# A change to a kernel

A Trainium2 kernel in Tile for eight cores. Each change is traced through the code before it is run; then its result is given, and at the end why.

## The inputs

From the reference program:

~~~python
kernel_name = 'mk_sandwich_d1_jaxref_r8_681cf9'
_drawn_inputs = setup_float32
def setup_float32(seed: int=0):
    np.random.seed(seed)
    _w = jnp.asarray
    def _L0_attn_setup():
        import jax, jax.numpy as jnp
        import numpy as np
        H = 16
        NB = 64
        NH = 6
        key = jax.random.key(0)
        k = jax.random.split(key, 6)
        E = 128
        B, S = (2, 256)
        return {'x': jax.random.normal(k[0], (B, S, E), jnp.float32), 'Wq': jax.random.normal(k[1], (E, E), jnp.float32) * E ** (-0.5), 'bq': jax.random.normal(k[2], (E,), jnp.float32) * 0.02, 'Wv': jax.random.normal(k[3], (E, E), jnp.float32) * E ** (-0.5), 'bv': jax.random.normal(k[4], (E,), jnp.float32) * 0.02, 'hyperplanes': jax.random.normal(k[5], (E // H + 1, NH), jnp.float32)}
    _L0_attn_in = _L0_attn_setup()
    def _L0_ffn_setup():
        import jax, jax.numpy as jnp
        import numpy as np
        D_IN, D_HID = (128, 512)
        def _ternary(key, shape):
            return jax.random.randint(key, shape, -1, 2).astype(jnp.float32)
        def _tlin(x, w, s):
            return jnp.einsum('bsi,oi->bso', x, w) * s
        key = jax.random.key(0)
        ks = jax.random.split(key, 12)
        inv = lambda fan: 1.0 / np.sqrt(fan).astype(np.float32)
        return {'x': jax.random.normal(ks[0], (4, 256, D_IN), dtype=jnp.float32), 'w1_w': _ternary(ks[1], (D_HID, D_IN)), 'w1_s': jax.random.uniform(ks[2], (D_HID,), dtype=jnp.float32) * inv(D_IN), 'w2_w': _ternary(ks[3], (D_HID, D_IN)), 'w2_s': jax.random.uniform(ks[4], (D_HID,), dtype=jnp.float32) * inv(D_IN), 'h1_w': _ternary(ks[5], (D_HID, D_HID)), 'h1_s': jax.random.uniform(ks[6], (D_HID,), dtype=jnp.float32) * inv(D_HID), 'h2_w': _ternary(ks[7], (D_HID, D_HID)), 'h2_s': jax.random.uniform(ks[8], (D_HID,), dtype=jnp.float32) * inv(D_HID), 'w3_w': _ternary(ks[9], (D_IN, D_HID)), 'w3_s': jax.random.uniform(ks[10], (D_IN,), dtype=jnp.float32) * inv(D_HID)}
    _L0_ffn_in = _L0_ffn_setup()
    _d = {'L0_attn_x': _L0_attn_in['x'], 'L0_attn_Wq': _L0_attn_in['Wq'], 'L0_attn_bq': _L0_attn_in['bq'], 'L0_attn_Wv': _L0_attn_in['Wv'], 'L0_attn_bv': _L0_attn_in['bv'], 'L0_attn_hyperplanes': _L0_attn_in['hyperplanes'], 'L0_ffn_w1_w': _L0_ffn_in['w1_w'], 'L0_ffn_w1_s': _L0_ffn_in['w1_s'], 'L0_ffn_w2_w': _L0_ffn_in['w2_w'], 'L0_ffn_w2_s': _L0_ffn_in['w2_s'], 'L0_ffn_h1_w': _L0_ffn_in['h1_w'], 'L0_ffn_h1_s': _L0_ffn_in['h1_s'], 'L0_ffn_h2_w': _L0_ffn_in['h2_w'], 'L0_ffn_h2_s': _L0_ffn_in['h2_s'], 'L0_ffn_w3_w': _L0_ffn_in['w3_w'], 'L0_ffn_w3_s': _L0_ffn_in['w3_s']}
    _x0 = _d['L0_attn_x']
    _d['L0_attn_x'] = jax.random.normal(jax.random.fold_in(jax.random.key(0), 1), (16, 512, 128), dtype=_x0.dtype)
    del _x0
    return _d
def setup_float32(seed=0):
    import zlib
    import numpy as np
    out = dict(_drawn_inputs(seed))
    spreads = {}
    factors = {'L0_attn_bv': 3.199}
    for name, (base, spread) in spreads.items():
        noise = np.random.default_rng([zlib.crc32(name.encode()), seed]).standard_normal(out[name].shape)
        drawn = base * np.exp(spread * noise) if base else spread * noise
        out[name] = jnp.asarray(drawn.astype(out[name].dtype))
    for name, factor in factors.items():
        out[name] = (out[name] * factor).astype(out[name].dtype)
    return out
def setup_inputs():
    return {k: jnp.asarray(v).astype(jnp.bfloat16) for k, v in setup_float32(0).items()}
~~~

## The kernel

This version passes the check below.

~~~python
import math
from concourse import mybir
import concourse.bass as bass
ALU = mybir.AluOpType
AF = mybir.ActivationFunctionType
AX = mybir.AxisListType
BF = mybir.dt.bfloat16
F32 = mybir.dt.float32
NB_ = 2
NT = 4
NH = 16
EPS = 1e-5
REC_LO, REC_HI = 1e-31, 1e31
BETA = math.sqrt(62.0 / math.sqrt(128.0))
def input_shard_spec():
    return {"L0_attn_x": (("core_a", "core_b", "hbm"), None, None)}
def kernel(tc, ins, outs):
    nc = tc.nc
    x_in = ins["L0_attn_x"]
    out = outs[0]
    from contextlib import ExitStack
    with ExitStack() as st:
        cp = st.enter_context(tc.sbuf_pool(name="const", bufs=1))
        wp = st.enter_context(tc.sbuf_pool(name="work", bufs=2))
        pp = st.enter_context(tc.psum_pool(name="ps", bufs=1))
        dp = st.enter_context(tc.tile_pool(name="dram", bufs=1, space=bass.MemoryType.DRAM))
        arm_on = []
        def psS(dt=F32):
            if arm_on:
                return psM(dt)
            return pp.tile([128, 512 if dt == F32 else 1024], dt, name="s", bufs=7)
        def psM(dt=F32):
            return pp.tile([128, 512 if dt == F32 else 1024], dt, name="m", bufs=1)
        nc.scalar.preload_act_table_set("natural_log_exp_and_others")
        x_sb = cp.tile([128, NB_, NT, 128], BF, name="x_sb")
        wqv = cp.tile([128, 2, 128], BF, name="wqv")
        nc.sync.dma_start(out=x_sb[:, 0], in_=x_in[0, :, :].rearrange("(p i) e -> p i e", i=NT))
        nc.scalar.dma_start(out=wqv[:, 0], in_=ins["L0_attn_Wq"][:, :])
        nc.sync.dma_start(out=wqv[:, 1], in_=ins["L0_attn_Wv"][:, :])
        hyp = cp.tile([9, 6], BF, name="hyp")
        bqc = cp.tile([128, 1], BF, name="bqc")
        bvB = cp.tile([128, 128], BF, name="bvB")
        nc.scalar.dma_start(out=hyp[:], in_=ins["L0_attn_hyperplanes"][:, :])
        nc.sync.dma_start(out=bqc[:], in_=ins["L0_attn_bq"][:].unsqueeze(1))
        nc.sync.dma_start(out=x_sb[:, 1], in_=x_in[1, :, :].rearrange("(p i) e -> p i e", i=NT))
        nc.sync.dma_start(out=bvB[:], in_=ins["L0_attn_bv"][:].partition_broadcast(128))
        ident = cp.tile([128, 128], BF, name="ident")
        nc.gpsimd.memset(ident[:], 0.0)
        nc.gpsimd.affine_select(out=ident[:], in_=ident[:], compare_op=ALU.not_equal, fill=1.0, base=0,
                                pattern=[[-1, 128]], channel_multiplier=1)
        id4 = ident[:].rearrange("p (r k) -> p r k", r=4)
        idg = ident[:].rearrange("p (d g r) -> p g r d", g=4, r=4)
        ones = cp.tile([128, 128], BF, name="ones")
        nc.vector.memset(ones[:], 1.0)
        x_w = cp.tile([128, 512], BF, name="x_w")
        nc.vector.memset(x_w[:], 0.0)
        cst = cp.tile([128, 8], F32, name="cst")
        for col, val in ((0, EPS), (1, math.log(BETA)), (2, 0.0), (3, -0.5)):
            nc.vector.memset(cst[:, col:col + 1], val)
        cmat = cp.tile([128, 128], BF, name="cmat")
        nc.vector.tensor_scalar(cmat[:], ident[:], -1.0 / 128.0, None, ALU.add)
        SelL = cp.tile([128, 2, 4, 4, 32], BF, name="SelL")
        SelR = cp.tile([128, 2, 4, 4, 32], BF, name="SelR")
        selm = cp.tile([16, 4, 4, 32], BF, name="selm")
        w6 = cp.tile([128, 6], BF, name="w6")
        Vp = cp.tile([128, NB_ * 4, NT, 4, 32], BF, name="Vp")
        Vf = Vp[:].rearrange("p g t r k -> p (g t r) k")
        bm = cp.tile([128, 16], BF, name="bm")
        HB = cp.tile([128, 16, 6], BF, name="HB")
        pw = cp.tile([96, 16], BF, name="pw")
        thr = cp.tile([96, 1], F32, name="thr")
        bq = cp.tile([128, 1], F32, name="bq")
        lones = cp.tile([128, 1], F32, name="lones")
        mk8 = cp.tile([8, 4], BF, name="mk8")
        hmask = cp.tile([128, 1], F32, name="hmask")
        selbv = cp.tile([128, 8, 4, 9], BF, name="selbv")
        wh = cp.tile([128, 256], BF, name="wh")
        wl = cp.tile([128, 128], BF, name="wl")
        rep8 = cp.tile([8, 8, 16], BF, name="rep8")
        perm = cp.tile([128, 8, 16], BF, name="perm")
        hrep = cp.tile([9, 16, 6], BF, name="hrep")
        O = cp.tile([128, NB_ * NT, 128], F32, name="O")
        x1 = cp.tile([128, NB_ * NT, 128], F32, name="x1")
        rec_all = cp.tile([128, NB_ * 4, NT, 4], F32, name="rec_all")
        BB = cp.tile([128, NB_ * NH, 512], BF, name="BB")
        BT = cp.tile([128, NB_ * 4, NT, 4], F32, name="BT")
        flag = cp.tile([1, 1], mybir.dt.int32, name="flag")
        def consts_0():
            nc.vector.tensor_scalar(cmat[:], ident[:], -1.0 / 128.0, None, ALU.add)
            with nc.allow_low_precision(reason="one nonzero term"):
                nc.vector.tensor_reduce(out=bm[:], in_=ident[:].rearrange("p (d h) -> p h d", d=8), axis=AX.X, op=ALU.add)
            nc.vector.tensor_reduce(out=lones[:], in_=id4[:, :, 24:25], axis=AX.XY, op=ALU.add)
            nc.vector.tensor_reduce(out=hmask[:], in_=id4[:, :, 0:8], axis=AX.XY, op=ALU.add)
            nc.vector.tensor_scalar(hmask[:], hmask[:], 1.0 / 62.0, None, ALU.mult)
            nc.vector.tensor_tensor(mk8[:], ident[0:8, 0:4], ident[0:8, 4:8], ALU.add)
            nc.vector.tensor_copy(perm[:], ident[:].rearrange("p (h d) -> p d h", d=8))
            nc.vector.tensor_copy(rep8[:], ident[0:8, 0:8].unsqueeze(2).to_broadcast([8, 8, 16]))
            for n in range(6):
                nc.vector.memset(w6[:, n:n + 1], float(2 ** n))
            nc.gpsimd.memset(SelL[:], 0.0)
            pwt = cp.tile([96, 16, 6], BF, name="pwt")
            nc.gpsimd.tensor_tensor(pwt[:], ident[0:96, 0:96].rearrange("p (h n) -> p h n", n=6),
                                    w6[0:96].unsqueeze(1).to_broadcast([96, 16, 6]), ALU.mult)
            for c in (0, 1):
                nc.gpsimd.tensor_copy(SelL[:, 0, :, :, 8 * c:8 * c + 8], idg)
            nc.gpsimd.tensor_copy(SelL[:, 1, :, :, 16:24], idg)
            nc.gpsimd.memset(SelR[:], 0.0)
            for c in (0, 2):
                nc.gpsimd.tensor_copy(SelR[:, 0, :, :, 8 * c:8 * c + 8], idg)
            nc.gpsimd.tensor_copy(SelR[:, 1, :, :, 8:16], idg)
            nc.gpsimd.memset(selm[:], 0.0)
            nc.gpsimd.tensor_copy(selm[:, :, :, 24], ident[0:16, 0:16].rearrange("p (g r) -> p g r", g=4))
            nc.gpsimd.memset(one_row[:], 1.0)
            init_ones(0)
            init_ones(1)
            nc.gpsimd.memset(Vf[:, 0:64], 0.0)
            nc.gpsimd.memset(Vf[:, 0:64, 8:9], 1.0)
            return pwt
        def warm(n):
            ps = psM()
            for _ in range(n):
                nc.tensor.matmul(ps[:], lhsT=ones[:], rhs=x_w[:], start=True, stop=True)
        def consts_w():
            tp = psS(BF)
            for j in range(2):
                nc.tensor.transpose(tp[:, 128 * j:128 * j + 128], wqv[:, j], ident[:])
            wT = wp.tile([128, 256], BF, name="wT", bufs=1)
            nc.scalar.copy(wT[:, 0:128].rearrange("p (d h) -> p d h", d=8), tp[:, 0:128].rearrange("p (h d) -> p d h", d=8))
            nc.vector.tensor_copy(wT[:, 128:256], tp[:, 128:256])
            yield
            ps = psS()
            nc.tensor.matmul(ps[:, 0:256], lhsT=cmat[:], rhs=wT[:], start=True, stop=True)
            nc.scalar.copy(wh[:], ps[:, 0:256])
            yield
            nc.vector.tensor_tensor(wl[:], ps[:, 0:128], wh[:, 0:128], ALU.subtract)
        def consts_a():
            nc.vector.tensor_copy(hrep[:], hyp[:].unsqueeze(1).to_broadcast([9, 16, 6]))
            ps = psS()
            nc.tensor.matmul(ps[:, 0:6], lhsT=rep8[:].rearrange("p d h -> p (d h)"), rhs=hyp[0:8, :],
                             start=True, stop=True, skip_group_check=True)
            nc.tensor.matmul(ps[0:96, 6:7], lhsT=hrep[:].rearrange("p h n -> p (h n)"), rhs=ident[0:9, 8:9],
                             start=True, stop=True, skip_group_check=True)
            nc.vector.tensor_tensor(HB[:], bm[:].unsqueeze(2).to_broadcast([128, 16, 6]),
                                    ps[:, 0:6].unsqueeze(1).to_broadcast([128, 16, 6]), ALU.mult)
            nc.tensor.matmul(ps[:, 8:9], lhsT=perm[:].rearrange("p d h -> p (d h)"), rhs=bqc[:], start=True, stop=True, skip_group_check=True)
            nc.vector.tensor_scalar(bq[:], ps[:, 8:9], BETA, None, ALU.mult)
            nc.vector.tensor_scalar(thr[:], ps[0:96, 6:7], -BETA, None, ALU.mult)
        def consts_b():
            sb4 = selbv[:, 0:4, :, 0:8]
            nc.gpsimd.tensor_tensor(sb4, bvB[:].rearrange("p (g r d) -> p g r d", g=4, r=4),
                                    id4[:, :, 8:9].unsqueeze(1).to_broadcast([128, 4, 4, 8]), ALU.mult)
            nc.gpsimd.tensor_tensor(sb4, sb4, id4[:, :, 0:8].unsqueeze(1).to_broadcast([128, 4, 4, 8]), ALU.add)
            nc.gpsimd.tensor_copy(selbv[:, 0:4, :, 8], id4[:, :, 8].unsqueeze(1).to_broadcast([128, 4, 4]))
            nc.gpsimd.memset(Vf[:, 64:], 0.0)
            nc.gpsimd.memset(Vf[:, 64:, 8:9], 1.0)
        def layernorm_stats(src, nt, name, bias_col, use_pool=False):
            mv = wp.tile([128, nt, 2], F32, name=name + "mv")
            stt = wp.tile([128, nt, 6], F32, name=name + "st")
            for i in range(nt):
                nc.vector.bn_stats(stt[:, i], src(i))
            for i in range(nt):
                nc.vector.bn_aggr(mv[:, i], stt[:, i])
            rs = wp.tile([128, nt], F32, name=name + "rs")
            if use_pool:
                ve = wp.tile([128, nt], F32, name=name + "ve")
                nc.gpsimd.tensor_scalar(ve[:], mv[:, :, 1], EPS, None, ALU.add)
                nc.gpsimd.tensor_tensor(rs[:], ve[:], cst[:, 3:4].to_broadcast([128, nt]), ALU.pow)
            else:
                ln = wp.tile([128, nt], F32, name=name + "ln")
                nc.scalar.activation(ln[:], mv[:, :, 1], AF.Ln, bias=cst[:, 0:1])
                nc.scalar.activation(rs[:], ln[:], AF.Exp, bias=cst[:, bias_col:bias_col + 1], scale=-0.5)
            return mv, rs
        st_b = [dict(L=[None] * 4, R=[None] * 4, H=[None] * 4) for _ in range(NB_)]
        bk_dram = [dp.tile([16, 512], BF, name="bkd%d" % b) for b in range(NB_)]
        La = cp.tile([128, 4 * NB_, 512], BF, name="La")
        Lt = [La[:, 4 * b:4 * b + 4] for b in range(NB_)]
        Ra = cp.tile([128, 4 * NB_, 512], BF, name="Ra")
        Rt = [Ra[:, 4 * b:4 * b + 4] for b in range(NB_)]
        Ha = cp.tile([128, 4 * NB_, 512], BF, name="Ha")
        Ht = [Ha[:, 4 * b:4 * b + 4] for b in range(NB_)]
        one_row = cp.tile([16, 512], BF, name="one_row")
        dL = [dp.tile([32, 16, 512], BF, name="dL%d" % b) for b in range(NB_)]
        dR = [dp.tile([32, 16, 512], BF, name="dR%d" % b) for b in range(NB_)]
        dH = [dp.tile([32, 16, 512], BF, name="dH%d" % b) for b in range(NB_)]
        def evac_L(b, g, ps):
            nc.scalar.activation(Lt[b][:, g], ps[:], AF.Identity, bias=lones[:])
            nc.gpsimd.tensor_scalar(Ht[b][:, g], Lt[b][:, g], hmask[:], None, ALU.mult)
        def st_rows(dst, lo, src):
            nc.sync.dma_start(out=dst[lo:lo + 8].rearrange("d h f -> (d h) f"), in_=src[:])
        def ld_rows(t, n, src, g0):
            for r in range(4):
                nc.sync.dma_start(out=t[32 * r:32 * r + n, g0:4], in_=src[:].rearrange("k (g r) f -> r k g f", r=4)[r, :, g0:4])
        def init_ones(b):
            nc.sync.dma_start(out=dL[b][24], in_=one_row[:])
            for t, lo in ((dL[b], 25), (dR[b], 25), (dH[b], 8)):
                nc.sync.dma_start(out=t[lo:32].rearrange("k h f -> h k f"), in_=x_w[0:16, :].unsqueeze(1).to_broadcast([16, 32 - lo, 512]))
        def mm_R(b, g, ps):
            S = st_b[b]
            nc.tensor.matmul(ps[:], lhsT=SelR[:, 0, g].rearrange("p r k -> p (r k)"), rhs=S["HI"][:], start=True, stop=False)
            nc.tensor.matmul(ps[:], lhsT=SelR[:, 1, g].rearrange("p r k -> p (r k)"), rhs=S["LO"][:], start=False, stop=False)
        def end_R(b, g, ps):
            nc.tensor.matmul(ps[:], lhsT=selm[:, g].rearrange("p r k -> p (r k)"), rhs=st_b[b]["mrow"][:], start=False, stop=True)
            nc.scalar.copy(Rt[b][:, g], ps[:])
        def prep(b):
            S = st_b[b]
            first = b == 0
            tp = psS(BF)
            for i in range(NT):
                nc.tensor.transpose(tp[:, 128 * i:128 * i + 128], x_sb[:, b, i], ident[:])
            xT = wp.tile([128, 512], BF, name="xT")
            nc.scalar.copy(xT[:], tp[:, 0:512])
            mv, rs = layernorm_stats(lambda i: x_sb[:, b, i], NT, "l1", 1)
            yield
            rs8 = wp.tile([128, 8], BF, name="rs8")
            nc.vector.tensor_copy(rs8[:, 0:4], rs[:])
            nc.vector.tensor_tensor(rs8[:, 4:8], rs[:], rs8[:, 0:4], ALU.subtract)
            rt = psS(BF)
            nc.tensor.transpose(rt[0:8, 0:128], rs8[:], ident[:])
            zr = wp.tile([8, NT, 128], BF, name="zr")
            nc.vector.tensor_tensor(zr[:], mk8[:].unsqueeze(2).to_broadcast([8, NT, 128]),
                                    rt[0:8, 0:128].unsqueeze(1).to_broadcast([8, NT, 128]), ALU.mult)
            yield
            pr = psS()
            nc.tensor.matmul(pr[:], lhsT=wh[:, 0:128], rhs=xT[:], start=True, stop=False)
            nc.tensor.matmul(pr[:], lhsT=wl[:], rhs=xT[:], start=False, stop=True)
            rb_ps = psS()
            nc.tensor.matmul(rb_ps[:], lhsT=ones[0:8, :], rhs=zr[:].rearrange("p t e -> p (t e)"), start=True, stop=True)
            prs = wp.tile([128, 512], F32, name="prs", bufs=1)
            nc.scalar.copy(prs[:], pr[:])
            yield
            Pf = wp.tile([128, 512], F32, name="Pf", bufs=1)
            nc.vector.tensor_tensor(Pf[:], prs[:], rb_ps[:], ALU.mult)
            HI = cp.tile([128, 512], BF, name="HI%d" % b)
            LO = cp.tile([128, 512], BF, name="LO%d" % b)
            S["HI"], S["LO"] = HI, LO
            nc.scalar.activation(HI[:], Pf[:], AF.Identity, bias=bq[:])
            yield
            nc.vector.scalar_tensor_tensor(LO[:], Pf[:], bq[:], HI[:], ALU.add, ALU.subtract)
            bp = psS()
            nc.tensor.matmul(bp[0:96, :], lhsT=HB[:].rearrange("p h n -> p (h n)"), rhs=HI[:], start=True, stop=False)
            if first:
                Lps = psS()
                nc.tensor.matmul(Lps[:], lhsT=SelL[:, 0, 0].rearrange("p r k -> p (r k)"), rhs=HI[:], start=True, stop=False)
            nc.tensor.matmul(bp[0:96, :], lhsT=HB[:].rearrange("p h n -> p (h n)"), rhs=LO[:], start=False, stop=True)
            if first:
                nc.tensor.matmul(Lps[:], lhsT=SelL[:, 1, 0].rearrange("p r k -> p (r k)"), rhs=LO[:], start=False, stop=True)
            pm = wp.tile([128, 2], F32, name="pm")
            nc.vector.tensor_reduce(out=pm[:, 0:1], in_=HI[:], axis=AX.X, op=ALU.max)
            g0 = 1 if first else 0
            st_rows(dL[b], 0, HI)
            st_rows(dL[b], 8, HI)
            st_rows(dL[b], 16, LO)
            ld_rows(Lt[b], 32, dL[b], g0)
            hd = wp.tile([128, 512], BF, name="hd", bufs=1)
            nc.gpsimd.tensor_scalar(hd[:], HI[:], 1.0 / 62.0, 1.0, ALU.mult, ALU.mult)
            st_rows(dH[b], 0, hd)
            ld_rows(Ht[b], 32, dH[b], g0)
            if first:
                evac_L(b, 0, Lps)
            sq = wp.tile([128, 512], BF, name="sq", bufs=1)
            nc.gpsimd.tensor_tensor(sq[:], HI[:], HI[:], ALU.mult)
            yield
            bits = wp.tile([96, 512], BF, name="bits")
            nc.vector.tensor_scalar(bits[:], bp[0:96, :], thr[:], None, ALU.is_ge)
            nc.vector.tensor_reduce(out=pm[:, 1:2], in_=HI[:], axis=AX.X, op=ALU.min)
            Bb = BB[:, NH * b:NH * b + NH]
            S["Bb"] = Bb
            def bcast(hs):
                for h in hs:
                    ps = psS()
                    nc.tensor.matmul(ps[:], lhsT=pw[:, h:h + 1].to_broadcast([96, 128]), rhs=bits[:], start=True, stop=True)
                    nc.scalar.copy(Bb[:, h], ps[:])
            if first:
                bcast((0, 1))
            bt_ps = psS()
            for i in range(NT):
                nc.tensor.matmul(bt_ps[:, 16 * i:16 * i + 16], lhsT=bits[:, 128 * i:128 * i + 128], rhs=pw[:], start=(i == 0), stop=(i == 3), skip_group_check=True)
            nc.vector.tensor_copy(BT[:, 4 * b:4 * b + 4], bt_ps[:, 0:64].rearrange("p (t g r) -> p g t r", t=4, g=4))
            yield
            c1 = wp.tile([128, 512], BF, name="c1", bufs=1)
            c2 = wp.tile([128, 512], BF, name="c2", bufs=1)
            nc.vector.tensor_scalar(c1[:], HI[:], pm[:, 0:1], None, ALU.mult)
            nc.vector.tensor_scalar(c2[:], HI[:], pm[:, 1:2], None, ALU.mult)
            nc.vector.tensor_tensor(c1[:], c1[:], c2[:], ALU.max)
            bk = psS()
            nc.tensor.matmul(bk[0:16, :], lhsT=pw[:], rhs=bits[:], start=True, stop=True)
            bkr = wp.tile([16, 512], BF, name="bkr")
            nc.scalar.copy(bkr[:], bk[0:16, :])
            nc.sync.dma_start(out=bk_dram[b][:], in_=bkr[:])
            for g in range(1 if first else 0, 4):
                nc.sync.dma_start(out=Bb[:, 4 * g:4 * g + 4], in_=bk_dram[b][4 * g:4 * g + 4, :].partition_broadcast(128))
            if first:
                bcast((2, 3))
            st_rows(dR[b], 0, HI)
            st_rows(dR[b], 8, LO)
            st_rows(dR[b], 16, HI)
            yield
            es = psS()
            ct = psS(BF)
            for i in range(NT):
                nc.tensor.transpose(ct[:, 128 * i:128 * i + 128], c1[:, 128 * i:128 * i + 128], ident[:])
            for i in range(NT):
                nc.tensor.matmul(es[:, 16 * i:16 * i + 16], lhsT=sq[:, 128 * i:128 * i + 128], rhs=bm[:], start=(i == 0), stop=(i == 3), skip_group_check=True)
            em = wp.tile([128, NT * 16], F32, name="em")
            em3 = em[:].rearrange("p (t h) -> p t h", t=4)
            nc.vector.tensor_reduce(out=em3, in_=ct[:, 0:512].rearrange("p (t d h) -> p t h d", t=4, d=8), axis=AX.X, op=ALU.max)
            nc.vector.tensor_tensor(em[:], em[:], es[:, 0:64], ALU.max)
            mn = wp.tile([128, NT, 16], BF, name="mn")
            nc.vector.tensor_scalar(mn[:].rearrange("p t h -> p (t h)"), em[:], -63.0 / 62.0, -5.0, ALU.mult, ALU.add)
            yield
            if first:
                Rps = psS()
                mm_R(b, 0, Rps)
            set_mrow(b, lambda i: mn[:, i])
            if first:
                end_R(b, 0, Rps)
            nc.sync.dma_start(out=dR[b][24], in_=S["mrow"][:])
            ld_rows(Rt[b], 32, dR[b], g0)
            yield
            vps = psS()
            for i in range(NT):
                nc.tensor.matmul(vps[:, 128 * i:128 * i + 128], lhsT=xT[:, 128 * i:128 * i + 128], rhs=wh[:, 128:256], start=(i == 0), stop=(i == 3), skip_group_check=True)
            rsv = wp.tile([128, NT], F32, name="rsv")
            nc.gpsimd.tensor_scalar(rsv[:], rs[:], 1.0 / BETA, 1.0, ALU.mult, ALU.mult)
            for i in range(NT):
                nc.scalar.activation(Vp[:, 4 * b:4 * b + 4, i, :, 0:8], vps[:, 128 * i:128 * i + 128].rearrange("p (g r d) -> p g r d", g=4, r=4), AF.Copy, scale=rsv[:, i:i + 1])
            yield
        def set_mrow(b, cols):
            mp = psS()
            for i in range(NT):
                nc.tensor.matmul(mp[0:16, 128 * i:128 * i + 128], lhsT=cols(i), rhs=ident[:], start=(i == 0), stop=(i == 3), skip_group_check=True)
            mrow = wp.tile([16, 512], BF, name="mrow")
            nc.scalar.copy(mrow[:], mp[0:16, :])
            st_b[b]["mrow"] = mrow
        OFF = (0, 512, 896, 1152)
        SYM = {(g, half): False for g in range(4) for half in range(2)}
        scur = {}
        mcur = {}
        Ecur = {}
        units = [(b, g, half, i) for b in range(NB_) for g in range(4) for i in range(NT) for half in range(2)]
        def do_s(u):
            if u >= len(units):
                return
            b, g, half, i = units[u]
            S = st_b[b]
            L = Lt[b][:, g]
            sym = SYM[g, half]
            c0 = 128 * i if sym else 0
            w = 512 - c0
            if sym and i == 0:
                for j in range(2):
                    mcur[b, g, half, j] = wp.tile([128, 1280], BF, name="M", bufs=6)
            sp = []
            for j in range(2):
                r = 2 * half + j
                rr = slice(32 * r, 32 * r + 32)
                ps = psS()
                nc.tensor.matmul(ps[:, 0:w], lhsT=L[rr, 128 * i:128 * i + 128], rhs=Ht[b][rr, g, c0:512], start=True, stop=True)
                sp.append(ps)
            for j in range(2):
                h = 4 * g + 2 * half + j
                dst = mcur[b, g, half, j][:, OFF[i]:OFF[i] + w] if sym else sp[j][:]
                nc.vector.scalar_tensor_tensor(dst, S["Bb"][:, h, c0:512], BT[:, 4 * b + g, i, h % 4:h % 4 + 1], sp[j][:, 0:w], ALU.is_equal, ALU.mult)
            scur[u] = sp
        def do_a(u):
            b, g, half, i = units[u]
            S = st_b[b]
            L, R = Lt[b][:, g], Rt[b][:, g]
            sym = SYM[g, half]
            A = [psS() for _ in range(2)] if sym else scur[u]
            for j in range(2):
                r = 2 * half + j
                rr = slice(32 * r, 32 * r + 32)
                nc.tensor.matmul(A[j][:], lhsT=L[rr, 128 * i:128 * i + 128], rhs=R[rr, :], start=sym, stop=not sym, skip_group_check=True)
            if sym:
                for j in range(2):
                    M = mcur[b, g, half, j]
                    for k in range(i):
                        o = OFF[k] + 128 * (i - k)
                        nc.tensor.matmul(A[j][:, 128 * k:128 * k + 128], lhsT=M[:, o:o + 128], rhs=ident[:], start=False, stop=False, skip_group_check=True)
                    nc.tensor.matmul(A[j][:, 128 * i:512], lhsT=ident[:], rhs=M[:, OFF[i]:OFF[i] + 512 - 128 * i], start=False, stop=True, skip_group_check=True)
            for j in range(2):
                E = wp.tile([128, 512], BF, name="E", bufs=20)
                nc.scalar.activation(E[:], A[j][:], AF.Exp)
                Ecur[b, g, i, 2 * half + j] = E
        otc = {}
        def av_part(b, g, i):
            if i == 0:
                otc[b, g] = psM()
            OT = otc[b, g]
            for r in range(4):
                nc.tensor.matmul(OT[32 * r:32 * r + 32, :], lhsT=Vp[:, 4 * b + g, i, r, :], rhs=Ecur[b, g, i, r][:],
                                 start=(i == 0), stop=(i == NT - 1), skip_group_check=True)
        def av_end(b, g):
            OTs = wp.tile([128, 512], BF, name="OTs")
            nc.scalar.copy(OTs[:], otc[b, g][:])
            yield
            ot = psM()
            otv = ot[:].rearrange("p (t r k) -> p t r k", t=4, r=4)
            for i in range(NT):
                nc.tensor.matmul(otv[:, i, :, 0:9], lhsT=OTs[:, 128 * i:128 * i + 128], rhs=selbv[:, g], start=(i == 0), stop=(i == 3), skip_group_check=True)
            Og = O[:, NT * b:NT * b + NT, 32 * g:32 * g + 32].rearrange("p t (r d) -> p t r d", d=8)
            rec = rec_all[:, 4 * b + g]
            if b == 1 and g == 3:
                nc.vector.reciprocal(rec, otv[:, :, :, 8])
                nc.vector.tensor_tensor(Og, otv[:, :, :, 0:8], rec.unsqueeze(3).to_broadcast([128, NT, 4, 8]), ALU.mult)
            else:
                ots = wp.tile([128, NT, 4, 8], F32, name="ots")
                nc.vector.reciprocal(rec, otv[:, :, :, 8])
                nc.scalar.copy(ots[:], otv[:, :, :, 0:8])
                nc.gpsimd.tensor_tensor(Og, ots[:], rec.unsqueeze(3).to_broadcast([128, NT, 4, 8]), ALU.mult)
            yield
        xn2T = cp.tile([128, NB_, 512], BF, name="xn2T")
        def post_attn(b, bg=False):
            eng = nc.gpsimd if bg else nc.vector
            sl = slice(NT * b, NT * b + NT)
            def stats(src, name):
                stt = wp.tile([128, NT, 6], F32, name=name + "st")
                mv = wp.tile([128, NT, 2], F32, name=name + "mv")
                for i in range(NT):
                    nc.vector.bn_stats(stt[:, i], src[:, NT * b + i])
                    if i % 2 == 1:
                        yield
                for i in range(NT):
                    nc.vector.bn_aggr(mv[:, i], stt[:, i])
                yield
                rs = wp.tile([128, NT], F32, name=name + "rs")
                ve = wp.tile([128, NT], F32, name=name + "ve")
                nc.gpsimd.tensor_scalar(ve[:], mv[:, :, 1], EPS, None, ALU.add)
                nc.gpsimd.tensor_tensor(rs[:], ve[:], cst[:, 3:4].to_broadcast([128, NT]), ALU.pow)
                yield
                yield
                res[name] = (mv, rs)
            res = {}
            yield from stats(O, "l2")
            mv, rs = res["l2"]
            t = wp.tile([128, NT, 128], F32, name="lt")
            for i in range(NT):
                eng.tensor_scalar(t[:, i], O[:, NT * b + i], mv[:, i, 0:1], rs[:, i:i + 1], ALU.subtract, ALU.mult)
            eng.tensor_tensor(x1[:, sl], t[:], x_sb[:, b], ALU.add)
            for _ in range(4 if bg else 0):
                yield
            yield from stats(x1, "l3")
            mv, rs = res["l3"]
            xn = wp.tile([128, NT, 128], BF, name="xn2")
            for i in range(NT):
                eng.tensor_scalar(xn[:, i], x1[:, NT * b + i], mv[:, i, 0:1], rs[:, i:i + 1], ALU.subtract, ALU.mult)
            for _ in range(4 if bg else 0):
                yield
            tp = psS(BF)
            for i in range(NT):
                nc.tensor.transpose(tp[:, 128 * i:128 * i + 128], xn[:, i], ident[:])
            if bg:
                nc.scalar.copy(xn2T[:, b], tp[:, 0:512])
            else:
                nc.vector.tensor_copy(xn2T[:, b], tp[:, 0:512])
            yield
        w1T = cp.tile([128, 4, 128], BF, name="w1T")
        w2T = cp.tile([128, 4, 128], BF, name="w2T")
        h1T = cp.tile([128, 4, 512], BF, name="h1T")
        h2T = cp.tile([128, 4, 512], BF, name="h2T")
        w3T = cp.tile([128, 4, 128], BF, name="w3T")
        def prep_weights():
            nc.gpsimd.tensor_copy(sc[:], sc_b[:])
            nc.gpsimd.tensor_scalar(sh[:], sc[:, 0:4], 0.5, 1.0, ALU.mult, ALU.mult)
            nc.gpsimd.tensor_tensor(s12[:], sh[:], sc[:, 4:8], ALU.mult)
            nc.gpsimd.tensor_scalar(w3n[:], w3n[:], sc[:, 16:17], 1.0, ALU.mult, ALU.mult)
            def tr(srcs, dst):
                tp = psS(BF)
                for j, src in enumerate(srcs):
                    nc.tensor.transpose(tp[:, 128 * j:128 * j + 128], src, ident[:])
                nc.scalar.copy(dst, tp[:, 0:512])
            tr([w1n[:, m] for m in range(4)], w1T[:].rearrange("p m o -> p (m o)"))
            yield
            tr([w2n[:, m] for m in range(4)], w2T[:].rearrange("p m o -> p (m o)"))
            yield
            for (src, dst) in ((h1n, h1T), (h2n, h2T)):
                for k in range(4):
                    tr([src[:, m, 128 * k:128 * k + 128] for m in range(4)], dst[:, k])
                    yield
            tr([w3n[:, 128 * k:128 * k + 128] for k in range(4)], w3T[:].rearrange("p k o -> p (k o)"))
            yield
        gT, h1o, h2o = [None] * 2, [None] * 2, [None] * 2
        def ff():
            return cp.tile([128, 4, 512], BF, name="ff", bufs=4)
        yo = cp.tile([128, NB_ * NT, 128], BF, name="yo")
        def ffn_a_m(b, m):
            if gT[b] is None:
                gT[b] = ff()
            p1 = psS()
            nc.tensor.matmul(p1[:], lhsT=w1T[:, m], rhs=xn2T[:, b], start=True, stop=True)
            s = wp.tile([128, 512], BF, name="silu", bufs=2)
            nc.scalar.activation(s[:], p1[:], AF.Silu, scale=sc[:, m:m + 1])
            p2 = psS()
            nc.tensor.matmul(p2[:], lhsT=w2T[:, m], rhs=xn2T[:, b], start=True, stop=True)
            nc.vector.scalar_tensor_tensor(gT[b][:, m], p2[:], sc[:, 4 + m:5 + m], s[:], ALU.mult, ALU.mult)
        def ffn_a_bg(b):
            gT[b] = ff()
            for m in range(4):
                p1 = psS()
                nc.tensor.matmul(p1[:], lhsT=w1T[:, m], rhs=xn2T[:, b], start=True, stop=True)
                t = wp.tile([128, 512], F32, name="silu_t", bufs=2)
                u = wp.tile([128, 512], F32, name="silu_u", bufs=2)
                nc.scalar.activation(t[:], p1[:], AF.Tanh, scale=sh[:, m:m + 1])
                nc.scalar.activation(u[:], p1[:], AF.Copy, scale=s12[:, m:m + 1])
                yield
                p2 = psS()
                nc.tensor.matmul(p2[:], lhsT=w2T[:, m], rhs=xn2T[:, b], start=True, stop=True)
                a = wp.tile([128, 512], BF, name="silu_a", bufs=2)
                nc.scalar.copy(a[:], p2[:])
                nc.gpsimd.tensor_scalar(t[:], t[:], 1.0, 1.0, ALU.add, ALU.mult)
                nc.gpsimd.tensor_tensor(u[:], t[:], u[:], ALU.mult)
                nc.gpsimd.tensor_tensor(gT[b][:, m], u[:], a[:], ALU.mult)
                yield
        def ffn_h(src, wT, dst, sbase, b, cols=slice(0, 512)):
            if dst[b] is None:
                dst[b] = ff()
            for m in range(4):
                ps = psS()
                n = cols.stop - cols.start
                for k in range(4):
                    nc.tensor.matmul(ps[:, 0:n], lhsT=wT[:, k, 128 * m:128 * m + 128], rhs=src[b][:, k, cols], start=(k == 0), stop=(k == 3))
                nc.scalar.activation(dst[b][:, m, cols], ps[:, 0:n], AF.Gelu, scale=sc[:, sbase + m:sbase + m + 1])
                yield
        def ffn_out(b, t0=0, n=NT, use_pool=True):
            ps = psS()
            for j in range(n):
                i = t0 + j
                for k in range(4):
                    nc.tensor.matmul(ps[:, 128 * j:128 * j + 128], lhsT=h2o[b][:, k, 128 * i:128 * i + 128], rhs=w3T[:, k],
                                     start=(j == 0 and k == 0), stop=(j == n - 1 and k == 3), skip_group_check=True)
            mv, rs = layernorm_stats(lambda j: ps[:, 128 * j:128 * j + 128], n, "l4", 2, use_pool=use_pool)
            t = wp.tile([128, NT, 128], F32, name="lt4")
            for j in range(n):
                nc.vector.tensor_scalar(t[:, j], ps[:, 128 * j:128 * j + 128], mv[:, j, 0:1], rs[:, j:j + 1], ALU.subtract, ALU.mult)
            sl = slice(NT * b + t0, NT * b + t0 + n)
            nc.vector.tensor_tensor(yo[:, sl], t[:, 0:n], x1[:, sl], ALU.add)
        def drain(gen):
            for _ in gen:
                pass
        sc_b = cp.tile([128, 17], BF, name="sc_b")
        sc = cp.tile([128, 17], F32, name="sc")
        sh = cp.tile([128, 4], F32, name="sh")
        s12 = cp.tile([128, 4], F32, name="s12")
        w1n = cp.tile([128, 4, 128], BF, name="w1n")
        w2n = cp.tile([128, 4, 128], BF, name="w2n")
        h1n = cp.tile([128, 4, 512], BF, name="h1n")
        h2n = cp.tile([128, 4, 512], BF, name="h2n")
        w3n = cp.tile([128, 512], BF, name="w3n")
        def load_weights():
            nc.sync.dma_start(out=w1n[:], in_=ins["L0_ffn_w1_w"][:, :].rearrange("(m p) i -> p m i", p=128))
            nc.sync.dma_start(out=w2n[:], in_=ins["L0_ffn_w2_w"][:, :].rearrange("(m p) i -> p m i", p=128))
            nc.sync.dma_start(out=h1n[:], in_=ins["L0_ffn_h1_w"][:, :].rearrange("(m p) i -> p m i", p=128))
            nc.sync.dma_start(out=h2n[:], in_=ins["L0_ffn_h2_w"][:, :].rearrange("(m p) i -> p m i", p=128))
            nc.sync.dma_start(out=w3n[:], in_=ins["L0_ffn_w3_w"][:, :])
            for k, n in enumerate(("w1_s", "w2_s", "h1_s", "h2_s")):
                nc.sync.dma_start(out=sc_b[:, 4 * k:4 * k + 4], in_=ins["L0_ffn_" + n][:].rearrange("(m p) -> p m", p=128))
            nc.sync.dma_start(out=sc_b[:, 16:17], in_=ins["L0_ffn_w3_s"][:].unsqueeze(1))
        ET = mybir.EngineType
        def check_den():
            ra = rec_all[:].rearrange("p g t r -> p (g t r)")
            ok = wp.tile([128, 128], F32, name="ok", bufs=1)
            cnt = wp.tile([128, 1], F32, name="cnt", bufs=1)
            cntb = wp.tile([128, 1], BF, name="cntb", bufs=1)
            nc.vector.scalar_tensor_tensor(ok[:], ra, REC_HI, ra, ALU.is_le, ALU.mult)
            nc.vector.tensor_scalar(ok[:], ok[:], REC_LO, None, ALU.is_ge)
            nc.vector.tensor_reduce(out=cnt[:], in_=ok[:], axis=AX.X, op=ALU.add)
            nc.vector.tensor_copy(cntb[:], cnt[:])
            ps = psS()
            nc.tensor.matmul(ps[0:1, 0:1], lhsT=cntb[:], rhs=ones[:, 0:1], start=True, stop=True)
            nc.vector.tensor_scalar(flag[:], ps[0:1, 0:1], 16383.5, None, ALU.is_lt)
        def exact_rerun():
            def scores(k, ki, r):
                rr = slice(32 * r, 32 * r + 32)
                lt = Tc[0][rr, :]
                ps = psS()
                nc.tensor.matmul(ps[:], lhsT=lt, rhs=Tc[1][rr, :], start=True, stop=True)
                nc.vector.scalar_tensor_tensor(ps[:], B3[:, k, r].rearrange("p o f -> p (o f)"), BTf[:, ki, r:r + 1].rearrange("p o f -> p (o f)"), ps[:], ALU.is_equal, ALU.mult)
                nc.tensor.matmul(ps[:], lhsT=lt, rhs=Tc[2][rr, :], start=False, stop=True, skip_group_check=True)
                return ps
            def stage(k):
                for j, t in ((1, Ha), (2, Ra)):
                    Tc[j] = wp.tile([128, 512], BF, name=("hd", "c1", "c2")[j], bufs=1)
                    nc.gpsimd.tensor_copy(Tc[j][:], t[:, k].rearrange("p o f -> p (o f)"))
            def stage_i(ki):
                Tc[0] = wp.tile([128, 512], BF, name="hd", bufs=1)[:, 0:128]
                nc.gpsimd.tensor_copy(Tc[0], La[:].rearrange("p k (i f) -> p (k i) f", f=128)[:, ki].rearrange("p o f -> p (o f)"))
            Tc = [None] * 3
            arm_on.append(1)
            BTf = BT[:].rearrange("p k i r -> p (k i) r")
            B3 = BB[:].rearrange("p (k r) f -> p k r f", r=4)
            keep = wp.tile([128, 1], F32, name="keep", bufs=1)
            mx = wp.tile([128, 8, NT, 4], F32, name="mx", bufs=1)
            mxf = mx[:].rearrange("p k i r -> p (k i) r")
            mn = wp.tile([128, NT, 16], BF, name="mnx", bufs=1)
            Of = wp.tile([128, 8, NT, 4, 8], F32, name="Of", bufs=1)
            nc.vector.tensor_scalar(keep[:], lones[:], -1.0, 1.0, ALU.mult, ALU.add)
            nc.vector.tensor_scalar(Ra[:], Ra[:], keep[:], None, ALU.mult)
            nc.gpsimd.tensor_copy(selbv[:, 4:8], selbv[:, 0:4])
            with tc.For_i(0, 32, 1, hint_engines=()) as v:
                k = bass.ds(v // 4, 1)
                ki = bass.ds(v, 1)
                stage(k)
                stage_i(ki)
                for r in range(4):
                    nc.vector.tensor_reduce(out=mxf[:, ki, r:r + 1].rearrange("p o f -> p (o f)"), in_=scores(k, ki, r)[:], axis=AX.X, op=ALU.max)
            with tc.For_i(0, NB_, 1, hint_engines=()) as bv:
                nc.vector.tensor_scalar(mn[:].rearrange("p i (g r) -> p g i r", g=4), mx[:, bass.ds(bv * 4, 4)], -1.0, None, ALU.mult)
                set_mrow(0, lambda i: mn[:, i])
                with tc.For_i(0, 4, 1, hint_engines=()) as gv:
                    kv = bv * 4 + gv
                    k = bass.ds(kv, 1)
                    stage(k)
                    ps = psS()
                    nc.tensor.matmul(ps[:], lhsT=selm[:, bass.ds(gv, 1)].rearrange("p o r k -> p (o r k)"), rhs=st_b[0]["mrow"][:], start=True, stop=True)
                    nc.vector.tensor_tensor(Tc[2][:], Tc[2][:], ps[:], ALU.add)
                    acc = wp.tile([128, 512], F32, name="Pf", bufs=1)
                    nc.vector.memset(acc[:], 0.0)
                    with tc.For_i(0, NT, 1, hint_engines=()) as iv:
                        ki = bass.ds(kv * 4 + iv, 1)
                        stage_i(ki)
                        Vc = wp.tile([128, 4, 32], BF, name="Vc", bufs=1)
                        nc.gpsimd.tensor_copy(Vc[:], Vp[:].rearrange("p k i r c -> p (k i) r c")[:, ki].rearrange("p o r c -> p (o r) c"))
                        Es = []
                        for r in range(4):
                            ps = scores(k, ki, r)
                            Es.append(wp.tile([128, 512], BF, name="E", bufs=20))
                            nc.scalar.activation(Es[r][:], ps[:], AF.Exp)
                        OT = psM()
                        for r in range(4):
                            nc.tensor.matmul(OT[32 * r:32 * r + 32, :], lhsT=Vc[:, r, :], rhs=Es[r][:], start=True, stop=True, skip_group_check=True)
                        nc.vector.tensor_tensor(acc[:], acc[:], OT[:], ALU.add)
                    OTs = wp.tile([128, 512], BF, name="OTs")
                    nc.scalar.copy(OTs[:], acc[:])
                    ot = psM()
                    otv = ot[:].rearrange("p (t r k) -> p t r k", t=4, r=4)
                    for i in range(NT):
                        nc.tensor.matmul(otv[:, i, :, 0:9], lhsT=OTs[:, 128 * i:128 * i + 128], rhs=selbv[:, k].rearrange("p o r k -> p (o r) k"),
                                         start=(i == 0), stop=(i == 3), skip_group_check=True)
                    rec = wp.tile([128, NT, 4], F32, name="rec", bufs=1)
                    nc.vector.reciprocal(rec[:], otv[:, :, :, 8])
                    nc.vector.tensor_tensor(Of[:, k].rearrange("p o t r d -> p (o t) r d"), otv[:, :, :, 0:8],
                                            rec[:].unsqueeze(3).to_broadcast([128, NT, 4, 8]), ALU.mult)
            for b in range(NB_):
                nc.vector.tensor_copy(O[:, NT * b:NT * b + NT].rearrange("p t (g c) -> p g t c", g=4),
                                      Of[:, 4 * b:4 * b + 4].rearrange("p g t r d -> p g t (r d)"))
                drain(post_attn(b))
            for m in range(4):
                ffn_a_m(0, m)
            for src, wT, dst, sb in ((gT, h1T, h1o, 8), (h1o, h2T, h2o, 12)):
                with tc.For_i(0, 4, 1, hint_engines=()) as mv:
                    ps = psS()
                    for k in range(4):
                        nc.tensor.matmul(ps[:], lhsT=wT[:, k, bass.ds(mv * 128, 128)], rhs=src[0][:, k], start=(k == 0), stop=(k == 3))
                    nc.scalar.activation(dst[0][:, bass.ds(mv, 1)].rearrange("p o f -> p (o f)"), ps[:], AF.Gelu, scale=sc[:, bass.ds(mv + sb, 1)])
            arm_on.pop()
        LA, AVLAG, WARM0, WARM1, WARM2 = 2, 2, 5, 2, 3
        with tc.manual_schedule(engines={ET.PE, ET.DVE, ET.Activation, ET.Pool, ET.SP}):
            pwt = consts_0()
            cw = consts_w()
            p0 = prep(0)
            p1 = prep(1)
            warm(WARM0)
            next(cw)
            next(p0)
            with nc.allow_low_precision(reason="one nonzero term"):
                nc.vector.tensor_reduce(out=pw[:], in_=pwt[:], axis=AX.X, op=ALU.add)
            next(cw)
            drain(cw)
            next(p0)
            consts_a()
            next(p0)
            next(p1)
            next(p0)
            warm(WARM1)
            next(p0)
            next(p1)
            next(p1)
            next(p0)
            next(p1)
            next(p0)
            next(p1)
            consts_b()
            next(p0)
            next(p1)
            do_s(0)
            next(p0)
            load_weights()
            next(p1)
            do_s(1)
            next(p1)
            next(p0)
            next(p1)
            next(p1)
            fifo = []
            def idle(n):
                for _ in range(n):
                    yield
            def gsteps(fn, *args):
                fn(*args)
                yield
            fifo.append(idle(10))
            fifo.append(prep_weights())
            avf, pst = [], []
            def misc():
                while fifo:
                    try:
                        next(fifo[0])
                        return
                    except StopIteration:
                        fifo.pop(0)
            avq = []
            for u in range(len(units)):
                do_a(u)
                do_s(u + LA)
                b, g, half, i = units[u]
                if avq and avq[0][0] <= u:
                    _, ab, ag, ai = avq.pop(0)
                    av_part(ab, ag, ai)
                    if ai == 3:
                        avf.append(av_end(ab, ag))
                        if ag == 3:
                            pst.append(post_attn(ab, bg=ab == 0))
                            pst.append(ffn_a_bg(ab))
                if avf:
                    if next(avf[0], 1):
                        avf.pop(0)
                elif pst:
                    if next(pst[0], 1):
                        pst.pop(0)
                else:
                    misc()
                if half == 1:
                    avq.append((u + AVLAG, b, g, i))
            while fifo:
                misc()
            for q in avf + pst:
                drain(q)
            def fill(n):
                ps = psS()
                for _ in range(n):
                    nc.tensor.matmul(ps[:], lhsT=ones[:], rhs=x_w[:], start=True, stop=True)
            nc.scalar.preload_act_table_set("gelu_and_others")
            for _, ab, ag, ai in avq:
                fill(2)
                av_part(ab, ag, ai)
            ae = av_end(1, 3)
            next(ae)
            hs = ffn_h(gT, h1T, h1o, 8, 0)
            next(hs)
            next(ae)
            pa = post_attn(1)
            next(pa)
            next(pa)
            checked = []
            for gen in (hs, ffn_h(h1o, h2T, h2o, 12, 0)):
                for _ in gen:
                    next(pa, None)
                    if not checked:
                        checked.append(check_den())
            drain(pa)
            bad = nc.values_load(flag[0:1, 0:1], engines=mybir.ALL_ENGINES, min_val=0, max_val=1,
                                 skip_runtime_bounds_check_because="the flag is the result of a comparison, 0 or 1")
        with tc.If(bad == 0, preferred_fallthrough_block=False, label="safe") as cmp:
            pass
        with cmp.Else():
            exact_rerun()
        ov = out[:, :, :].rearrange("(r b) (p i) e -> p r b i e", b=NB_, i=NT)
        def gather(b, t0=0, n=NT, dst=0, engs=None):
            ev = BB[:, NH * b + dst:NH * b + dst + 2 * n].rearrange("p a f -> p (a f)").rearrange("p (r f) -> p r f", r=8)
            with tc.collective(replica_groups=[list(range(8))], shared_outs=[ev], sems=1) as cc:
                (recv,) = cc.sems
                cc.remote_dma_broadcast_einops(ev, yo[:, NT * b + t0:NT * b + t0 + n].rearrange("p t e -> p (t e)"), remote_sem=recv, repeat="R p f -> S p R f")
                cc.wait_inc(recv, 16, acquire=[ev])
            engs = engs or (nc.sync, nc.scalar)
            for k, eng in enumerate(engs):
                w = 8 // len(engs)
                eng.dma_start(out=ov[:, w * k:w * k + w, b, t0:t0 + n].rearrange("p r i e -> p r (i e)"), in_=ev[:, w * k:w * k + w])
        with tc.manual_schedule(engines={ET.PE, ET.DVE, ET.Activation}):
            for m in range(4):
                ffn_a_m(1, m)
            nc.scalar.preload_act_table_set("gelu_and_others")
            ffn_out(0)
            drain(ffn_h(gT, h1T, h1o, 8, 1))
        gather(0, engs=(nc.sync, nc.sync))
        with tc.manual_schedule(engines={ET.PE, ET.DVE, ET.Activation}):
            drain(ffn_h(h1o, h2T, h2o, 12, 1, slice(0, 256)))
            h2b = ffn_h(h1o, h2T, h2o, 12, 1, slice(256, 512))
            next(h2b)
            next(h2b)
            ffn_out(1, 0, 2)
            drain(h2b)
            nc.scalar.preload_act_table_set("natural_log_exp_and_others")
        gather(1, 0, 2, engs=(nc.sync,))
        ffn_out(1, 2, 2, use_pool=False)
        gather(1, 2, 2, dst=4)
~~~

## The check

Each version is built for the chip and then run in the instruction-level simulator with its race detector on. The run must end, and the outputs must be finite and agree with the reference within bounds. A version can fail by a data race, a semaphore race, a deadlock, NaN or inf, wrong values, a read of memory that it has not written, or a refusal by the build. The simulator fills memory that was never written with NaN and refuses most reads of bytes that still belong to an earlier tile. Tile gives a tile its slot at its first write; tiles of one tag take their slots in the order in which the code first writes them, while other ready work may be reordered; a deadlock over slots is found when the kernel is built.

## Change 1, to the kernel above

~~~diff
--- before.py
+++ after.py
@@ -438,14 +438,14 @@
             for i in range(NT):
                 eng.tensor_scalar(t[:, i], O[:, NT * b + i], mv[:, i, 0:1], rs[:, i:i + 1], ALU.subtract, ALU.mult)
             eng.tensor_tensor(x1[:, sl], t[:], x_sb[:, b], ALU.add)
-            for _ in range(4 if bg else 0):
+            for _ in range(3 if bg else 0):
                 yield
             yield from stats(x1, "l3")
             mv, rs = res["l3"]
             xn = wp.tile([128, NT, 128], BF, name="xn2")
             for i in range(NT):
                 eng.tensor_scalar(xn[:, i], x1[:, NT * b + i], mv[:, i, 0:1], rs[:, i:i + 1], ALU.subtract, ALU.mult)
-            for _ in range(4 if bg else 0):
+            for _ in range(3 if bg else 0):
                 yield
             tp = psS(BF)
             for i in range(NT):
@@ -710,6 +710,7 @@
                     except StopIteration:
                         fifo.pop(0)
             avq = []
+            ended = 0
             for u in range(len(units)):
                 do_a(u)
                 do_s(u + LA)
@@ -719,16 +720,16 @@
                     av_part(ab, ag, ai)
                     if ai == 3:
                         avf.append(av_end(ab, ag))
-                        if ag == 3:
-                            pst.append(post_attn(ab, bg=ab == 0))
-                            pst.append(ffn_a_bg(ab))
                 if avf:
                     if next(avf[0], 1):
                         avf.pop(0)
-                elif pst:
+                        ended += 1
+                        if ended == 4:
+                            pst += [post_attn(0, bg=True), ffn_a_bg(0)]
+                if pst:
                     if next(pst[0], 1):
                         pst.pop(0)
-                else:
+                elif not avf:
                     misc()
                 if half == 1:
                     avq.append((u + AVLAG, b, g, i))
~~~

### Trace

1. The diff, hunk by hunk.
 - `post_attn`: two idle loops go from 4 bare yields to 3 when `bg`. They emit no instructions; only the step count changes.
 - Loop prologue: a new Python integer `ended = 0`.
 - Loop body: the appends of `post_attn` and `ffn_a_bg` at `ag == 3` go. The pair for batch 0 is queued when the fourth `av_end` is exhausted. `elif pst` becomes `if pst`, and `else: misc()` becomes `elif not avf: misc()`. Touched indirectly: `O`, `x1`, `xn2T`, `gT[0]`, the work tags `l2*`, `l3*`, `lt`, `xn2`, `silu_*`, and PSUM tags `s` (7 banks) and `m` (1 bank).

2. When does each `av_end` start and stop? There are 2·4·4·2 = 64 units, with u = 8G + 2i + half and G = 4b+g. `avq.append((u + AVLAG, ...))` runs at odd u, so group G's last part is emitted at 8G+9. `av_end` yields None twice, so `next(avf[0],1)` is falsy at 8G+9 and 8G+10 and returns 1 at 8G+11. G=0 runs at 9, 10, 11; G=3 at 33, 34, 35; G=6 at 57, 58, 59. G=7 would be due at 65, outside the loop. This timing is independent of `pst`, so the `m` sequence is untouched.

3. Does `ended == 4` pick the right moment? Pops occur at u = 11, 19, 27, 35, so the fourth is G=3, batch 0's last group. The count then goes 5, 6, 7 and the equality never fires again. The removed append could also have served `ab == 1`, but (1,3,3) is due at u=65 and is taken by the post-loop `for _, ab, ag, ai in avq`, which has no append. So batch 1 never had a `post_attn` or `ffn_a_bg` queued here: it is served by `pa = post_attn(1)` and `ffn_a_m(1, m)`. Nothing is lost.

4. Is `O` for batch 0 written before `bn_stats(stt[:, i], src[:, NT * b + i])`? The G=3 write is `nc.gpsimd.tensor_tensor(Og, ots[:], ...)` in the second `av_end` step, u=34. The first `post_attn` step is at u=35, after the pop. G=0..2 wrote at 10, 18, 26. The four 32-column blocks of `O[:, 0:4]` are all written earlier in program order, and Tile derives the Pool-to-DVE semaphore from the overlap.

5. How far do the new generators get? `stats` yields 2 + 1 + 2 = 5 times. `post_attn(0)` yields 5 + 3 + 5 + 3 + 1 = 17 times: u=35..51, popped at 52. `ffn_a_bg(0)` yields 8 times: u=53..60, popped at 61. `pst` is empty before the loop ends, so `for q in avf + pst` drains nothing. `gT[0]` is set at u=53 and its last column block is emitted at u=60, before `ffn_h(gT, h1T, h1o, 8, 0)`.

6. Are the weights ready for `ffn_a_bg`? Before u=35, `misc` runs whenever `avf` is empty at the test, which now includes the pop iterations: u = 0..8 (9 calls), 11..16, 19..24, 27..32 (6 each), 27 in all. `idle(10)` uses ten calls; call 11 meets its StopIteration and, through the `while`, runs the first `prep_weights` step in the same call. Its eleven yields end at call 21, and call 22 finishes it, at u=27. Thus `sc`, `sh`, `s12`, `w1T` and `w2T` are emitted long before u=53. The first step falls at u=12; its sources come from `load_weights()` issued before the loop, with tracked DMA dependencies.

7. Could running `av_end` and a `pst` step in one iteration deadlock on PSUM? Shared iterations emitting both are u = 41, 42, 49, 50, 57, 58. `av_end` takes only `m`; `post_attn` and `ffn_a_bg` take only `s`. Ordering for `m`: at 8G+9 the copy to `OTs` releases the accumulator, at 8G+10 `ot` takes it and its readers are emitted, and at 8G+11 the next `av_part` with i=0 takes it. That holds as before.

8. Tag `s`: at u=53, after `do_a(53)` the exps release unit 53's pair; units 54 and 55 hold four banks after `do_s(55)`. The `pst` step takes one bank, `p1`, and emits both readers (Tanh and Copy) before its yield; `p2` likewise with `nc.scalar.copy(a[:], p2[:])`. At most one extra bank is taken per iteration. Even in strict rotation, the tile seven allocations back is at least two pairs old with all its readers already emitted. Every slot wait refers to earlier emitted work, so the five in-order queues cannot cycle.

9. Work tags with two slots: `l2mv` and `l2rs` live across yields, but are allocated once per `post_attn`, and batch 1's comes later. `silu_t` and `silu_u` are allocated at step one of each m and last read at step two, before the next m. `ots` and `OTs` belong only to `av_end`. No tag has a third tile ahead of a pending reader.

10. Do removed yields break an order? The idle loops emitted nothing, so `x1` and `xn` are followed by their readers, merely sooner. Reads of `x1` by `bn_stats` and of `xn` by the transposes are real dependencies, and stalls are the only effect. The same holds for Pool's write of `xn` at u=48 and the transposes at u=51.

11. Activation tables: Tanh now alternates with Exp inside the loop, from u=53 to 59, where earlier all of `ffn_a_bg` was drained afterwards. The Trainium skill on ScalarE lists tanh beside exp in `exp_and_others`; it does not list every member of the preloaded set. It does say the back end puts a load before an activation that needs one, so the worst case is extra time. The last Tanh, at u=59, precedes `preload_act_table_set("gelu_and_others")`.

12. Interleaved writes to `O`: for G=4..6 `av_end` writes `O[:, 4:8]` while `post_attn(0)` reads `O[:, 0:4]`, disjoint. `rec_all` indices differ per group, and `check_den` still comes after all of them. Accumulating score tiles sit in their own banks, so the new matmuls with `start=True` in other banks cannot clear their bits.

13. Weighing: no step leaves a fault. The riskiest new access is the read of `O` at u=35, directly behind its final write; the second `av_end` step at u=34, before the pop that raises `ended`, closes it. Values are computed by the same operations, only reordered. The forecast is a pass, with a small remainder for the table alternation.

Verdict before the run: it passes the check (chance of passing: 94 in 100).

### Result

The version passed the check.

## Why change 1 passed

A near version read memory that it had not written, or went out of bounds:

~~~text
concourse.bass_interp.WorkerFailure: Worker process crashed during simulation: 1 (exit code 1), 2 (exit code 1), 3 (exit code 1), 4 (exit code 1), 5 (exit code 1), 6 (exit code 1), 7 (exit code 1), 8 (exit code 1)
Worker 1 raised RuntimeError: Attempt to read data for sbuf tensor O_153 (id: 35) accessed memory that's partially uninitialized
(The other workers' errors are in this exception's `raised`, and on stderr.)
~~~

From that version to this one:

~~~diff
--- before.py
+++ after.py
@@ -711,4 +711,5 @@
                         fifo.pop(0)
             avq = []
+            ended = 0
             for u in range(len(units)):
                 do_a(u)
@@ -720,10 +721,10 @@
                     if ai == 3:
                         avf.append(av_end(ab, ag))
-                        if ag == 3:
-                            pst.append(post_attn(ab, bg=ab == 0))
-                            pst.append(ffn_a_bg(ab))
                 if avf:
                     if next(avf[0], 1):
                         avf.pop(0)
+                        ended += 1
+                        if ended == 4:
+                            pst += [post_attn(0, bg=True), ffn_a_bg(0)]
                 if pst:
                     if next(pst[0], 1):
~~~

The easiest place to break is the first background read of `O` for batch 0, because `post_attn(0, bg=True)` can now step in the same iteration as an `av_end`.

Group 3's last `av_part` is emitted at u=33. Its `av_end` copies `OTs` at u=33, writes `Og` (columns 96 to 127 of `O[:, 0:4]`) at u=34, and is exhausted at u=35. Only then does `if ended == 4:` queue the pair, so the first `bn_stats` on `O` is emitted at u=35, after all four column blocks.

The near version queued at `if ag == 3:`, at u=33. With an independent `if pst:`, `post_attn` would step in that same iteration and emit `bn_stats` on `O[:, 0]` and `O[:, 1]` one iteration before group 3's write. The message fits: `O_153` "partially uninitialized", three blocks written and the fourth not. It does not name the reading instruction, but those two `bn_stats` are the only reads of `O` that the near version emits before group 3's write.

In the kernel before the change the early append was harmless. `elif pst` held `post_attn` back while `avf` was nonempty, so its first step fell at u=36.

The deciding rule comes from the language description: Tile tracks dependencies through each tile's access history. A read emitted before its write therefore has no producer to wait for.

On a chip. No chip run of this version is shown, and a pass in the simulator leaves that open.

The trace in hindsight. The forecast was right, for the right cause: step 4 decided it, with `Og` at u=34 and the first read at u=35.

Step 7 is false in "shared iterations emitting both are u = 41, 42, 49, 50, 57, 58": at 41, 42, 49 and 50 `post_attn` is in its bare yields and emits nothing, so only 57 and 58 emit both.

Step 9 is false in "`ots` and `OTs` belong only to `av_end`": `exact_rerun` also takes a tile named `OTs`, though it is emitted after the loop and changes nothing here.

Step 12 is false in "for G=4..6 `av_end` writes `O[:, 4:8]` while `post_attn(0)` reads": its last read of `O` is at u=40, and those writes fall at 42, 50 and 58. The regions are disjoint anyway.

The pass settles the slot order of tags `s` and `m` for the build. The table alternation of step 11 cost no correctness in the simulator; its time is not shown.

To carry over. When a generator that was gated by `elif` becomes free to step beside its producer, count the iteration of the producer's last write and of the consumer's first read, and check that queueing happens only after that write is emitted.
